# Transformer block: gated FFN, causal grouped-query attention with rotary embedding, second FFN

A Trainium2 kernel in raw Bass, and a series of changes to it. Each change is traced through the code, then its result is given.

The kernel runs a gated feed-forward phase, a projection to queries, keys and values, causal attention over 16 groups of four heads, an output projection and a second feed-forward phase. Each engine has its own program per phase, and semaphore waits order them. In attention TensorE follows one `ORDER` string per group: it interleaves score heads two units ahead in `s_ps`, maximum scores for the next groups in `m_ps`, transposes of the softmax shift, and value products in `o_ps`. VectorE reduces the maxima, GpSimd splits them into shift rows and masks the diagonal blocks, ScalarE takes the exponentials into five `probs` buffers, and SyncE moves rows and sums. The PSUM banks are listed anew for each phase, so the second feed-forward's `ffn2_xt_ps` lies on the banks of `m_ps[0]` and `m_ps[1]`.

## The inputs

The reference program's inputs, by name, type and shape:

~~~text
L0_attn_x: float32 [2, 1024, 256]
L0_attn_Wq: float32 [256, 256]
L0_attn_bq: float32 [256]
L0_attn_Wk: float32 [256, 64]
L0_attn_bk: float32 [64]
L0_attn_Wv: float32 [256, 64]
L0_attn_bv: float32 [64]
L0_attn_Wo: float32 [256, 256]
L0_attn_bo: float32 [256]
L0_ffn_w_gate: float32 [256, 1024]
L0_ffn_w_up: float32 [256, 1024]
L0_ffn_w_down: float32 [1024, 256]
~~~

## The kernel

This version passes the check below. Parts that the changes do not touch are left out, as marked.

~~~python
import concourse.bass as bass
from concourse import mybir
from collections import namedtuple
from contextlib import ExitStack
F32 = mybir.dt.float32
F32R = mybir.dt.float32r
BF16 = mybir.dt.bfloat16
ALU = mybir.AluOpType
ACT = mybir.ActivationFunctionType
P = 128
EPS = 1e-5
ROPE_BASE = 10000.0
MASKED = -1.0e30
LOWEST = -3.0e38
def wait_apart(engine, sem, value, passed):
    engine.wait_ge(sem, value)
    engine.sem_inc(passed, 1)
def make_identity(pool, ident, signal):
    pool.memset(ident[:], 0.0).then_inc(signal, 1)
    pool.wait_ge(signal, 1)
    pool.affine_select(out=ident[:], in_=ident[:], compare_op=ALU.not_equal, fill=1.0, base=0,
                       pattern=[[-1, P]], channel_multiplier=1).then_inc(signal, 1)
# ... lines 23 to 26 left out
    def _(pe):
        for phase in phases:
            phase.tensor(pe)
    @block.scalar
    def _(act):
        for phase in phases:
            phase.scalar(act)
    @block.vector
    def _(dve):
        for phase in phases:
            phase.vector(dve)
    @block.gpsimd
    def _(pool):
        for phase in phases:
            phase.gpsimd(pool)
    @block.sync
    def _(sp):
        for phase in phases:
            phase.sync(sp)
class Region:
    def __init__(self, nc, at):
        self.nc, self.at = nc, at
    def take(self, name, shape, dt, over=None):
        if over is not None:
            return self.nc.alloc_sbuf_tensor_at(name, shape, dt, offset=over)
        size = 2 if dt == BF16 else 4
        for n in shape[1:]:
            size *= n
        at = self.at
        self.at += -(-size // 32) * 32
        return self.nc.alloc_sbuf_tensor_at(name, shape, dt, offset=at)
class Homes:
    def __init__(self, usual, homes):
        self.usual, self.homes = usual, homes
    def take(self, name, shape, dt):
        return self.homes.get(name, self.usual).take(name, shape, dt)
def next_free(nc):
    return -(-nc.sbuf_base // 32) * 32
def banks(nc, groups):
    with ExitStack() as listed:
        return [[listed.enter_context(nc.psum_tensor(name, shape, F32)) for name, shape in group] for group in groups]
class NormedChunks:
    def __init__(self, nc, ctx, tag, x, ident, N, keep_all=False, region=None, xt_ps=None):
# ... lines 70 to 74 left out
        TPC, C, KT = self.TPC, self.C, self.KT
        def sb(name, shape, dt):
            if region is not None:
                return region.take(f"{tag}_{name}", shape, dt)
            return ctx.enter_context(nc.sbuf_tensor(f"{tag}_{name}", shape, dt))
        def sem(name):
            return ctx.enter_context(nc.semaphore(f"{tag}_{name}"))
# ... lines 82 to 90 left out
        self.xt_ps = xt_ps if xt_ps is not None else ctx.enter_context(nc.psum_tensor(f"{tag}_xt_ps", [P, KT, N], F32))
# ... lines 92 to 101 left out
    def kept(self, c, t, tiles=1):
        return bass.ds(c * self.TPC + t, tiles) if self.keep_all else slice(t, t + tiles)
    def x_tile(self, c, t):
        return self.x[:, bass.ds((c * self.TPC + t) % self.TILES, 1), :].rearrange("p a c -> p (a c)")
# ... lines 106 to 115 left out
    def exponents(self, pool):
        pool.memset(self.minus_half[:], -0.5).then_inc(self.var_ready, 1)
# ... lines 118 to 129 left out
    def transpose(self, pe, c):
        for t in range(self.TPC):
            pe.wait_ge(self.xn_ready, c * self.TPC + t + 1)
            for k in range(self.KT):
                last = pe.transpose(self.xt_ps[:, k, t * P:(t + 1) * P], self.xn[:, t, k * P:(k + 1) * P],
                                    self.ident[:])
        last.then_inc(self.xt_done, 1)
    def high_parts(self, act, c, k):
        act.wait_ge(self.xt_done, c + 1)
        act.activation(self.xt_hi[:, k, :], self.xt_ps[:, k, :], ACT.Copy).then_inc(self.hi_ready, 1)
    def low_parts(self, dve, c, k):
        dve.wait_ge(self.hi_ready, c * self.KT + k + 1)
        dve.tensor_tensor(self.xt_lo[:, k, :], self.xt_ps[:, k, :], self.xt_hi[:, k, :].bitcast(F32), ALU.subtract)\
           .then_inc(self.lo_ready, 1)
# ... lines 144 to 158 left out
class WeightLoads:
    def __init__(self, nc, ctx, tag, loads):
        self.loads = loads
        self.loaded = [ctx.enter_context(nc.semaphore(f"{tag}_loaded{n}")) for n in range(len(loads))]
        self.hi_ready = ctx.enter_context(nc.semaphore(f"{tag}_w_hi_ready"))
        self.ready = ctx.enter_context(nc.semaphore(f"{tag}_w_ready"))
    def high_parts(self, act, n):
        _, _, read, hi, _ = self.loads[n]
        act.wait_ge(self.loaded[n], 16)
        act.activation(hi, read, ACT.Copy).then_inc(self.hi_ready, 1)
    def low_parts(self, dve, n):
        _, _, read, hi, lo = self.loads[n]
        dve.wait_ge(self.hi_ready, n + 1)
        dve.tensor_tensor(lo, read, hi.bitcast(F32), ALU.subtract).then_inc(self.ready, 1)
    def load(self, sp, n):
        dram, tile, *_ = self.loads[n]
        sp.dma_start(tile, dram).then_inc(self.loaded[n], 16)
# ... lines 176 to 178 left out
def ffn_programs(nc, ctx, tag, x, weights, tiles, first_loads=None, out_rows=None, joined=None, follower=None):
    _, TILES, C = x.shape
    KT = C // P
    wg, wu, wd = weights
    BLKS = wd[0].shape[1]
    J = 4
    N = 512
    TPC = N // P
    CHUNKS = TILES // TPC
    SPARSIFY_STEPS = 10
    HALVES = 2
    TPH = TPC // HALVES
    LAST = (CHUNKS * BLKS - 1) * J
    assert BLKS == 2 and CHUNKS >= 3
    def sb(name, shape, dt):
        return tiles.region.take(f"{tag}_{name}", shape, dt)
    def sem(name):
        return ctx.enter_context(nc.semaphore(f"{tag}_{name}"))
# ... lines 197 to 226 left out
    def before(c, blk):
        return (c, 0) if blk else (c - 1, 1)
    def tensor(pe):
# ... lines 230 to 270 left out
        def last_down():
            for half in range(HALVES):
# ... lines 273 to 277 left out
                pe.drain().then_inc(y_done, 1)
        def stage(c, blk, hidden=True, multiply=True, first=False, more=True):
            for j in range(J):
                if hidden:
# ... lines 282 to 315 left out
    def scalar(act):
        def high_part(c, blk, j):
            if j == 0:
                act.wait_ge(hs_free, c * BLKS + blk + 1)
            act.wait_ge(hs_ready, (c * BLKS + blk) * J + j + 1)
            act.activation(hs_hi[:, blk, j, :], hs[:, j, :], ACT.Copy).then_inc(hi_ready, 1)
        def last_high_part(half, j):
            act.wait_ge(hs_ready, LAST + half * J + j + 1)
            cols = slice(half * TPH * P, (half + 1) * TPH * P)
            act.activation(hs_hi[:, BLKS - 1, j, cols], hs[:, j, cols], ACT.Copy).then_inc(hi_ready, 1)
        def stage(c, blk, hidden=True, sparse=True, more=True):
            for j in range(J):
                n = (c * BLKS + blk) * J + j + 1
# ... lines 329 to 360 left out
        if follower:
            act.wait_ge(w_loads.ready, len(w_loads.loads))
            follower.high_weights(act)
        for c in range(1, CHUNKS - 1):
# ... lines 365 to 372 left out
    def vector(dve):
# ... lines 374 to 376 left out
            def mark(instruction):
                instruction.then_inc(dve_step, 1)
            def wait_step(n):
                dve.wait_ge(dve_step, b * SPARSIFY_STEPS + n)
# ... lines 381 to 408 left out
        def low_part(blk, j):
            dve.wait_ge(hi_ready, LAST - J + j + 1)
            dve.tensor_tensor(hs_lo[:, blk, j, :], hs[:, j, :], hs_hi[:, blk, j, :].bitcast(F32), ALU.subtract).then_inc(lo_ready, 1)
        def last_keep(half, j):
            op, bound = (ALU.is_le, 0.0) if j % 2 else (ALU.is_ge, 1.0)
            dve.wait_ge(dve_step, (CHUNKS * BLKS - 1) * SPARSIFY_STEPS + 7 + j)
            cols = slice(half * TPH * P, (half + 1) * TPH * P)
            dve.scalar_tensor_tensor(out=hs[:, j, cols], in0=rank[:, j, cols], scalar=bound, in1=h[:, BLKS - 1, j, cols],
                                     op0=op, op1=ALU.mult).then_inc(hs_ready, 1)
        def last_low_part(half, j):
            dve.wait_ge(hi_ready, LAST + half * J + j + 1)
            cols = slice(half * TPH * P, (half + 1) * TPH * P)
            dve.tensor_tensor(hs_lo[:, BLKS - 1, j, cols], hs[:, j, cols], hs_hi[:, BLKS - 1, j, cols].bitcast(F32),
                              ALU.subtract).then_inc(lo_ready, 1)
        def last_add(half):
            dve.wait_ge(y_done, CHUNKS + half)
            tiles = slice(half * TPH, (half + 1) * TPH)
            rows = x[:, bass.ds((CHUNKS - 1) * TPC + half * TPH, TPH), :].rearrange("p t c -> p (t c)")
            dve.scalar_tensor_tensor(out=rows, in0=y_ps[:, tiles, :].rearrange("p t c -> p (t c)"), scalar=0.5, in1=rows,
                                     op0=ALU.mult, op1=ALU.add).then_inc(y_added, 1)
        def add_down(c):
            dve.wait_ge(y_done, c + 1)
            rows = x[:, bass.ds(c * TPC, TPC), :].rearrange("p t c -> p (t c)")
            dve.scalar_tensor_tensor(out=rows, in0=y_ps[:].rearrange("p t c -> p (t c)"), scalar=0.5, in1=rows,
                                     op0=ALU.mult, op1=ALU.add).then_inc(y_added, 1)
        def stage(c, blk, hidden=True, sparse=True, add=True, more=True, extra={}):
            for j in range(J):
                if hidden:
# ... lines 437 to 497 left out
    def gpsimd(pool):
# ... lines 499 to 506 left out
        if first_loads:
            make_identity(pool, normed.ident, x_loads.ident_ready)
            pool.wait_ge(x_loads.ident_ready, 2)
            pool.tensor_copy(x_loads.ident_bf[:], normed.ident[:]).then_inc(x_loads.ident_ready, 1)
        if not joined:
            normed.inverse_deviation(pool, 0)
# ... lines 513 to 520 left out
    def sync(sp):
# ... lines 522 to 528 left out
        if out_rows is not None:
            for n in range(CHUNKS - 1 + HALVES):
                sp.wait_ge(y_added, n + 1)
                half = n - CHUNKS + 1
                rows = bass.ds(n * TPC, TPC) if half < 0 else bass.ds((CHUNKS - 1) * TPC + half * TPH, TPH)
                sp.dma_start(out_rows[:, rows, :], x[:, rows, :]).then_inc(stored, 16)
            sp.wait_ge(stored, (CHUNKS - 1 + HALVES) * 16)
        if follower:
            sp.wait_ge(w_loads.ready, len(w_loads.loads))
    return Programs(tensor, scalar, vector, gpsimd, sync)
def qkv_programs(nc, ctx, x, normed, FIRST, w_raw, raw_loaded, bias_cols, bv_row, cos_t, sin_t, q_rows, k_rows, v, group_rows, region, qk_ps, hooks):
    N = 512
    B_T = x.shape[1] * P
    CHUNKS = B_T // N
    QM = 2
    UNITS = QM + 1
    _, KVH, _, HD = v.shape
    KV = KVH * HD
    def sb(name, shape, dt):
        return region.take(f"qkv_{name}", shape, dt)
    def sem(name):
        return ctx.enter_context(nc.semaphore(f"qkv_{name}"))
    TPC, KT = normed.TPC, normed.KT
# ... lines 552 to 554 left out
    T = group_rows.T
# ... lines 556 to 563 left out
    def first_scores(pe):
        hooks["first_scores"](pe)
    def first_maxima(dve):
        hooks["first_maxima"](dve)
# ... lines 568 to 577 left out
    PARTS = 2
    stored = group_rows.stored
    def unit(pe, c, u, more=True):
        n = FIRST + c
        if c:
# ... lines 583 to 604 left out
    def first_units(pe):
        pe.wait_ge(w_lo_ready, 1)
        unit(pe, 0, 0)
        values(pe, 0)
        unit(pe, 0, 1)
    def second_tiles(pe):
        pe.wait_ge(v_ready, 1)
        normed.transpose(pe, FIRST + 1)
# ... lines 613 to 621 left out
    def high_weights(act):
        act.wait_ge(raw_loaded, 16)
        act.activation(w_hi[:], w_raw, ACT.Copy).then_inc(w_hi_ready, 1)
    def low_weights(dve):
        dve.wait_ge(w_hi_ready, 1)
        dve.tensor_tensor(w_lo[:], w_raw, w_hi[:].bitcast(F32), ALU.subtract).then_inc(w_lo_ready, 1)
    def scalar(act):
        def high(c, u):
            n = c * UNITS + u
            act.wait_ge(turned_ready, n + 1)
            act.wait_ge(stored[u][0], 16 * c)
            act.activation(parts[:, u, 0, :], turned[:, u, :], ACT.Copy).then_inc(hi_ready, 1)
        def chunk(c, last=False):
            for u in range(UNITS):
# ... lines 636 to 646 left out
        chunk(CHUNKS - 1, last=True)
    def turn(dve, c, u):
        n = c * UNITS + u
        dve.wait_ge(qk_done, n + 1)
# ... lines 651 to 658 left out
    def take_values(dve, c):
        dve.wait_ge(v_done, c + 1)
        dve.tensor_tensor(v[:, :, bass.ds(c * TPC, TPC), :], v_ps.rearrange("p t (h d) -> p h t d", d=HD),
                          bv[:].rearrange("p (h d) -> p h d", d=HD)[:, :, None, :].to_broadcast([P, KVH, TPC, HD]),
                          ALU.add).then_inc(v_ready, 1)
    def first_half(dve, c):
        if c + 1 < CHUNKS:
            normed.normalise(dve, FIRST + c + 1)
        turn(dve, c, 0)
        take_values(dve, c)
# ... lines 669 to 678 left out
    def second_chunk(dve):
        normed.statistics(dve, FIRST + 1)
        dve.wait_ge(tables_loaded, 4 * 16)
        first_half(dve, 0)
    def vector(dve):
        second_half(dve, 0)
        for c in range(1, CHUNKS):
            first_half(dve, c)
            second_half(dve, c)
    def gpsimd(pool):
        def add_turned(c, u):
            pool.wait_ge(by_ready, c * UNITS + u + 1)
            pool.tensor_tensor(turned[:, u, :], by_cos[:, u, :], by_sin[:, u, :], ALU.add).then_inc(turned_ready, 1)
# ... lines 692 to 707 left out
    def sync(sp):
# ... lines 709 to 712 left out
        def store(c):
            tokens = bass.ds(c * N, N)
            for u in range(UNITS):
                for part, ready in enumerate((hi_ready, lo_ready)):
                    rows = (q_rows[u * P:(u + 1) * P, PARTS * part:PARTS * (part + 1), tokens] if u < QM
                            else k_rows[:, part::PARTS, tokens])
                    src = parts[:rows.shape[0], u, part, :].bitcast(F32)
                    sp.wait_ge(ready, c * UNITS + u + 1)
                    sp.dma_start(rows, src[:, None, :].to_broadcast([rows.shape[0], PARTS, N]))\
                      .then_inc(stored[u][part], 16)
        FIRST_BATCH = T // N
        for c in range(FIRST_BATCH):
            store(c)
        group_rows.wait_stored(sp, FIRST_BATCH)
        sp.wait_ge(group_rows.filled, 2)
        group_rows.load_m(sp, 0)
        for c in range(FIRST_BATCH, CHUNKS):
            store(c)
            if c == FIRST_BATCH:
                group_rows.copy_s(sp, 0)
                sp.wait_ge(group_rows.filled, 4)
                group_rows.load_m(sp, 1)
    def banks_free(pe, bank):
        if bank == "m":
            pe.wait_ge(v_ready, CHUNKS)
# ... lines 738 to 741 left out
class GroupRows:
    LOADS = 2
    LANE = 64
    def __init__(self, nc, ctx, region, q_rows, k_rows, T, HD):
        HEADS, KVH = q_rows.shape[0] // HD, k_rows.shape[0] // HD
# ... lines 747 to 756 left out
        self.filled = ctx.enter_context(nc.semaphore("rows_filled"))
        self.s_loaded = [ctx.enter_context(nc.semaphore(f"s_loaded{e}")) for e in range(2)]
        self.m_loaded = [ctx.enter_context(nc.semaphore(f"m_loaded{e}")) for e in range(2)]
        self.stored = [[ctx.enter_context(nc.semaphore(f"rows_stored{u}_{part}")) for part in range(2)] for u in range(3)]
    def wait_stored(self, sp, chunks):
        for sems in self.stored:
            for sem in sems:
                sp.wait_ge(sem, 16 * chunks)
    def fill_q(self, pool, e):
        pool.memset(self.q[e][:].rearrange("p h t -> p (h t)").bitcast(F32), 0.0).then_inc(self.filled, 1)
    def fill_k(self, pool, e):
        pool.memset(self.k[e][:].bitcast(F32), -1.0).then_inc(self.filled, 1)
# ... lines 769 to 780 left out
class Output:
    def __init__(self, nc, ctx, late, hole, x, wo_rows, inverse_rows, KVH, QPK, HD, T, N, y_banks):
        self.x, self.wo_rows, self.KVH, self.QPK, self.HD, self.T, self.N = x, wo_rows, KVH, QPK, HD, T, N
        _, TILES, C = x.shape
# ... lines 785 to 788 left out
        KT = self.KT
        assert QPK * 32 == P and KT == 2 and TILES * P == 2 * T
        tokens = TILES * P
        def sem(name):
            return ctx.enter_context(nc.semaphore(f"out_{name}"))
# ... lines 794 to 823 left out
    def direct(self, g):
        return g // self.KVH == 1 and g % self.KVH >= self.KVH // 2
    def stores(self, g):
        return sum(2 * self.QPK if self.direct(n) else self.QPK + 1 for n in range(g % 2, g + 1, 2))
    def wait_stored(self, engine, g, qc):
        engine.wait_ge(self.stored[g % 2][qc], 16 * self.stores(g))
    def columns(self, b, qc):
        return slice(b * self.T + qc * self.N, b * self.T + (qc + 1) * self.N)
    def den_row(self, b, k, qc):
        return (qc * self.HEADS + k * self.PER_K) if b == 0 else (self.QC * self.HEADS + qc * self.PER_K)
    def store(self, queue, sums, g, qc, numerators=True, denominators=True):
        b, head = g // self.KVH, g % self.KVH * self.QPK
        k, first = head // self.PER_K, head % self.PER_K
        cols, HD, stored = self.columns(b, qc), self.HD, self.stored[g % 2][qc]
        for h in range(self.QPK):
            rows = slice((first + h) * HD, (first + h + 1) * HD)
            if self.direct(g) and denominators:
                queue.dma_start(self.den[rows, k, cols], sums[qc][32 * h + HD:32 * h + 2 * HD]).then_inc(stored, 16)
            if numerators:
                queue.dma_start(self.num[rows, k, cols], sums[qc][32 * h:32 * h + HD]).then_inc(stored, 16)
        if not self.direct(g):
            row = self.den_row(b, k, qc) + first
            queue.dma_start(self.den_rows[row:row + self.QPK], sums[qc][HD:P:32]).then_inc(stored, 16)
# ... lines 847 to 869 left out
    def split(self, pool, n):
# ... lines 871 to 874 left out
        num, hi = self.num[:, k, cols], self.at_hi[:, k, cols]
        pool.tensor_tensor(num, num, self.den[:, k, cols], ALU.mult).then_inc(self.quotient_ready, 1)
        pool.wait_ge(self.quotient_ready, n + 1)
        pool.tensor_copy(hi, num).then_inc(self.hi_ready, 1)
        pool.wait_ge(self.hi_ready, n + 1)
        pool.tensor_tensor(self.at_lo[:, k, cols], num, hi.bitcast(F32), ALU.subtract).then_inc(self.lo_ready, 1)
    def split_weights(self, pool):
        pool.wait_ge(self.wo_loaded, 16)
# ... lines 883 to 892 left out
    def last_split(self, dve, qc):
        cols = self.columns(1, qc)
        num, hi = self.num[:, 1, cols], self.at_hi[:, 1, cols]
        dve.wait_ge(self.last_inverted, self.PIECES * (qc + 1))
        dve.tensor_tensor(num, num, self.den[:, 1, cols], ALU.mult).then_inc(self.last_quotient, 1)
        dve.wait_ge(self.last_quotient, qc + 1)
        dve.tensor_copy(hi, num).then_inc(self.last_hi_ready, 1)
        dve.wait_ge(self.last_hi_ready, qc + 1)
        dve.tensor_tensor(self.at_lo[:, 1, cols], num, hi.bitcast(F32), ALU.subtract).then_inc(self.last_lo_ready, 1)
    def project(self, pe, pair):
        b, qc = divmod(pair // 2, self.QC)
        if pair == 0:
            pe.wait_ge(self.wo_lo_ready, 1)
        pe.wait_ge(self.lo_ready, len(self.EARLY) if b else self.KT * (qc + 1))
        if b == 1:
            pe.wait_ge(self.last_lo_ready, qc + 1)
        if pair >= 2:
            pe.wait_ge(self.y_added, pair - 1)
        for half in range(2):
            rows = slice((2 * pair + half) * P, (2 * pair + half + 1) * P)
# ... lines 913 to 918 left out
        last.then_inc(self.y_done, 1)
    def add(self, dve, pair, x_biased):
        dve.wait_ge(x_biased, 2 * pair + 2)
        dve.wait_ge(self.y_done, pair + 1)
        rows = self.x[:, 2 * pair:2 * pair + 2, :].rearrange("p t c -> p (t c)")
        dve.tensor_tensor(rows, self.y_ps[pair % 2][:].rearrange("p t c -> p (t c)"), rows, ALU.add).then_inc(self.y_added, 1)
def attention_programs(nc, ctx, group_rows, v, region, s_ps, m_ps, o_ps, output, normed, ident_bf, x, bo_row, T, HD, earlier):
    q, k, m_loaded = group_rows.q, group_rows.k, group_rows.m_loaded
    s_lane, m_lane = group_rows.s_lane, group_rows.m_lane
    ROWS = group_rows.ROWS
    SHIFT = 2
    KVH = v.shape[1]
    B = x.shape[1] * P // T
    GROUPS = B * KVH
    QPK = group_rows.QPK
    KB = T // P
    N = 512
    QC = T // N
    TPC = N // P
    SCALE = 1.0 / float(HD) ** 0.5
    assert QPK == 4 and QC == 2 and GROUPS % 2 == 0 and ROWS + SHIFT <= group_rows.LANE
    S_UNITS = []
# ... lines 941 to 945 left out
    SU = len(S_UNITS)
    SPAN = [slice(min(at for *_, at in pieces), N) for _, pieces in S_UNITS]
    MASKS = [[at for kb, _, _, at in pieces if kb >= TPC * qc] for qc, pieces in S_UNITS]
    DIAGONAL = [u for u in range(SU) if MASKS[u]]
    CHUNK_FIRST = [[q for q, _ in S_UNITS].index(qc) for qc in range(QC)]
    CHUNK_LAST = [first - 1 for first in CHUNK_FIRST[1:]] + [SU - 1]
    M_UNITS = [(t, h, kc, min(N, (t + 1) * P - kc * N)) for t in range(KB) for kc in range(t // TPC + 1)
               for h in range(QPK)]
    MU = len(M_UNITS)
    MU_HALF = TPC * QPK
    def fills(half):
        of = {cols: [unit for unit in half if unit[3] == cols] for cols in (P, 2 * P, 3 * P, N)}
        whole = [[unit] for unit in of[N]]
        three_one = [list(pair) for pair in zip(of[3 * P], of[P])]
        twos = [list(pair) for pair in zip(of[2 * P][::2], of[2 * P][1::2])]
        shared = [three_one[0], twos[0], *three_one[1:3], twos[1], three_one[3]]
        narrow, count = len(shared), len(whole) + len(shared)
        for i in range(count):
            turn = i * narrow // count != (i + 1) * narrow // count
            yield (shared if turn else whole).pop(0)
    M_FILLS = [*fills(M_UNITS[:MU_HALF]), *fills(M_UNITS[MU_HALF:])]
    M_UNITS = [unit for fill in M_FILLS for unit in fill]
    FILL_AT = [i for i, fill in enumerate(M_FILLS) for _ in fill]
    FILL_FIRST = [FILL_AT.index(i) for i in range(len(M_FILLS))]
    FILL_LAST = [first + len(fill) - 1 for first, fill in zip(FILL_FIRST, M_FILLS)]
    COLUMNS = [slice(0, unit[3]) if unit is fill[0] else slice(N - unit[3], N) for fill in M_FILLS for unit in fill]
    assert len(M_UNITS) == MU and all(sum(unit[3] for unit in fill) == N for fill in M_FILLS)
    AHEAD = 2
    M_BANKS = 4
    S_BANKS = 3
    LAST = GROUPS - 1
    ORDER = ("smmmssvsmsmmsmvsmstmmsmssmvmsssmm"
             "mmsmvmsmsmsmvsmsmsmvsmsmmsvsmssms"
             "msmmmsmmsvssmmmsmvssmmmmtssmsmvsmm")
    FIRST_MAXIMA = 16
    FIRST_TURNS = (26, 11)
    LEAD_IN = 1
    FIRST_HEADS = (AHEAD + LEAD_IN) * QPK
    assert [ORDER.count(kind) for kind in "smtv"] == [SU * QPK, MU, QC, SU]
    def steps(g):
        count = dict.fromkeys("smtv", 0)
        for kind in ORDER:
            n = count[kind]
            count[kind] += 1
            if kind == "s":
                n += (g * SU + AHEAD) * QPK
                taken = not FIRST_HEADS <= n < GROUPS * SU * QPK
            elif kind == "m":
                n += (g + 1) * MU + FIRST_MAXIMA
                taken = n >= GROUPS * MU
            elif kind == "t":
                n += (g + 1) * QC
                taken = n >= GROUPS * QC
            else:
                n += g * SU
                taken = n < LEAD_IN
            if not taken:
                yield kind, n
    first_steps = [*(("m", n) for n in range(FIRST_TURNS[0])), ("t", 0), *(("m", n) for n in range(FIRST_TURNS[0], MU + FIRST_TURNS[1])),
                   ("t", 1), *(("m", n) for n in range(MU + FIRST_TURNS[1], MU + FIRST_MAXIMA))]
    RING = [step for step in first_steps + [step for g in range(GROUPS) for step in steps(g) if step[0] in "mt"]
            if step[0] == "t" or step[1] % MU in FILL_FIRST]
    RING_BANK = {step: i % M_BANKS for i, step in enumerate(RING)}
    BANK_USER = dict(zip(RING[M_BANKS:], RING))
    def turn_bank(n):
        return RING_BANK["t", n]
    def unit_bank(n):
        return RING_BANK["m", n - n % MU + FILL_FIRST[FILL_AT[n % MU]]]
    def sb(name, shape, dt):
        return region.take(f"att_{name}", shape, dt)
    def sem(name):
        return ctx.enter_context(nc.semaphore(f"att_{name}"))
    vs = [sb(f"vs{e}", [P, KB, 32], F32) for e in range(2)]
    probs = [sb(f"probs{i}", [P, QPK, N], F32) for i in range(5)]
# ... lines 1020 to 1046 left out
    o_taken = sem("o_taken")
    passed = sem("passed")
    x_biased = sem("x_biased")
    banks_free, v_ready = earlier
    WEIGHTS_AT = 2
    FIRST_SCORES = M_BANKS
    assert FIRST_SCORES in FILL_FIRST
    S_FROM = 38
    STAGE_AT = LEAD_IN
    assert FIRST_HEADS <= (MU - S_FROM + 1) // 2 + FIRST_TURNS[1]
    PAIR_AFTER = {1: 0, 2: 1, 5: 2, 6: 3}
    TURN_AFTER = 7
    INVERT = {GROUPS // 2 + 2: 0, GROUPS // 2 + 6: 1}
    INVERT_AT = (6, 12, 18, 24)
    SPLIT = {GROUPS // 2 + 3: (0, 1), GROUPS // 2 + 4: (2, 3), GROUPS // 2 + 6: (4, 5)}
    def wait_bank(pe, step):
        if step in BANK_USER:
            kind, n = BANK_USER[step]
            if kind == "m":
                pe.wait_ge(m_taken, n - n % MU + FILL_LAST[FILL_AT[n % MU]] + 1)
            else:
                pe.wait_ge(shift_t_ready, n + 1)
    def maximum_scores(pe, n):
        g, m = divmod(n, MU)
        t, h, kc, cols = M_UNITS[m]
        if m == 0:
            pe.wait_ge(m_loaded[g % 2], 16 * 2 * (g // 2 + 1))
        wait_bank(pe, ("m", n))
        pe.matmul(m_ps[unit_bank(n)][:, COLUMNS[m]], q[g % 2][m_lane, h, t * P:(t + 1) * P],
                      k[g % 2][m_lane, kc * N:kc * N + cols],
                  start=True, stop=True).then_inc(m_done, 1)
    def turn_shift(pe, n):
        pe.wait_ge(shift_ready, n + 1)
        wait_bank(pe, ("t", n))
        for t in range(TPC):
            last = pe.transpose(t_ps[turn_bank(n)][:, t * P:(t + 1) * P],
                                shift[n % QC][:, t, :, :].rearrange("p h s -> p (h s)"), ident_bf[:])
        last.then_inc(t_done, 1)
    def first_scores(pe):
        banks_free(pe, "m")
        for n in range(FIRST_SCORES):
            maximum_scores(pe, n)
    def tensor(pe):
        def s_head(n):
            g, u, h = n // (SU * QPK), n // QPK % SU, n % QPK
            qc, pieces = S_UNITS[u]
            if h == 0 and u == 0:
                pe.wait_ge(s_loaded[g % 2], 16 * 2 * (g // 2 + 1))
            if h == 0 and u in CHUNK_FIRST:
                pe.wait_ge(shift_loaded[qc], 16 * QPK * (g + 2 if g == LAST else g + 1))
            if n >= S_BANKS:
                pe.wait_ge(exp_done, n - S_BANKS + 1)
            lane = m_lane if g == LAST and h % 2 else s_lane
            for kb, q0, w, at in pieces:
                last = pe.matmul(s_ps[n % S_BANKS][:, at:at + w], k[g % 2][lane, kb * P:(kb + 1) * P],
                                 q[g % 2][lane, h, qc * N + q0:qc * N + q0 + w], start=True, stop=True)
            last.then_inc(s_done, 1)
        def value_unit(g, u):
            qc, pieces = S_UNITS[u]
            n = g * SU + u
            if u == 0:
                pe.wait_ge(v_staged, g + 1)
            if u in CHUNK_FIRST:
                pe.wait_ge(o_taken, QC * g + qc)
            pe.wait_ge(exp_done, QPK * (n + 1))
            if u in DIAGONAL:
                pe.wait_ge(masked, g * sum(map(len, MASKS)) + sum(map(len, MASKS[:u + 1])))
            for kb, q0, w, at in pieces:
                for h in range(QPK):
                    last = pe.matmul(o_ps[32 * h:32 * (h + 1), q0:q0 + w], vs[g % 2][:, kb, :],
                                     probs[u % len(probs)][:, h, at:at + w],
                                     start=(u in CHUNK_FIRST), stop=(u in CHUNK_LAST), skip_group_check=True)
            last.then_inc(pv_done, 1)
        def group(g):
            for kind, n in steps(g):
                if kind == "s":
                    s_head(n)
                elif kind == "m":
                    maximum_scores(pe, n)
                elif kind == "t":
                    turn_shift(pe, n)
                else:
                    u = n % SU
                    value_unit(g, u)
                    if g == LAST and u in PAIR_AFTER:
                        if PAIR_AFTER[u] == 0:
                            pe.wait_ge(m_taken, GROUPS * MU)
                            pe.wait_ge(shift_t_ready, GROUPS * QC)
                        output.project(pe, PAIR_AFTER[u])
                    if g == LAST and u == TURN_AFTER:
                        normed.transpose(pe, 0)
# ... lines 1138 to 1150 left out
        for u in range(LEAD_IN):
            value_unit(0, u)
        for g in range(GROUPS):
            group(g)
    def m_unit(dve, g, m):
        t, h, kc, n = M_UNITS[m]
        bank, at = unit_bank(g * MU + m), COLUMNS[m]
        top_of = maxima[:, h, t, kc:kc + 1]
        if m in FILL_FIRST:
            wait_apart(dve, m_done, g * MU + FILL_LAST[FILL_AT[m]] + 1, passed)
        if kc == t // TPC:
            dve.tensor_tensor_reduce(out=scratch[bank][:, at], in0=m_ps[bank][:, at], in1=causal[:, N - n:], scale=1.0,
                                     scalar=LOWEST, op0=ALU.add, op1=ALU.max, accum_out=top_of).then_inc(m_taken, 1)
        else:
            dve.tensor_reduce(top_of, m_ps[bank][:, at], mybir.AxisListType.X, ALU.max).then_inc(m_taken, 1)
    def first_maxima(dve):
        dve.memset(maxima[:], LOWEST).then_inc(passed, 1)
        dve.wait_ge(passed, 1)
        dve.wait_ge(masks_ready, 2)
        for m in range(FIRST_SCORES):
            m_unit(dve, 0, m)
    def vector(dve):
        def join_maxima(g):
            dve.wait_ge(m_taken, (g + 1) * MU)
            dve.wait_ge(shift_ready, QC * g)
            dve.tensor_reduce(top[:], maxima[:, :, TPC:, :].rearrange("p h t k -> p t h k"), mybir.AxisListType.X, ALU.max)\
                .then_inc(top_ready, 1)
        def group(g):
            for m in range(MU):
                if g and m == 0:
                    dve.wait_ge(shift_ready, QC * (g - 1) + 1)
                if g or m >= FIRST_SCORES:
                    m_unit(dve, g, m)
                if g in INVERT and m in INVERT_AT:
                    output.invert(dve, INVERT[g], INVERT_AT.index(m))
            join_maxima(g)
# ... lines 1187 to 1199 left out
    def scalar(act):
        def exponentials(n):
            u, h = n // QPK % SU, n % QPK
            if h == 0:
                act.wait_ge(pv_done, n // QPK + 1)
            act.wait_ge(s_done, n + 1)
            act.activation(probs[u % len(probs)][:, h, SPAN[u]], s_ps[n % S_BANKS][:, SPAN[u]], ACT.Exp,
                           scale=SCALE).then_inc(exp_done, 1)
        def take_shift(n):
            act.wait_ge(t_done, n + 1)
            act.wait_ge(shift_loaded[n % QC], 16 * QPK * (n // QC))
            act.activation(shift_t[n % QC], t_ps[turn_bank(n)], ACT.Copy).then_inc(shift_t_ready, 1)
        def take_sums(g, qc):
            act.wait_ge(pv_done, g * SU + CHUNK_LAST[qc] + 1 + len(probs))
            if g:
                output.wait_stored(act, g - 1, qc)
            act.activation(sums[qc][:], o_ps[:], ACT.Copy).then_inc(o_taken, 1)
        take_shift(0)
        for n in range(FIRST_HEADS):
# ... lines 1219 to 1231 left out
        take_sums(*ended.pop())
        act.wait_ge(o_taken, QC * GROUPS)
        output.store(act, sums, LAST, QC - 1, numerators=False)
    def gpsimd(pool):
        def mask(g, u):
            wait_apart(pool, exp_done, QPK * (g * SU + u + 1), passed)
            for at in MASKS[u]:
                blk = probs[u % len(probs)][:, :, at:at + P]
# ... lines 1240 to 1246 left out
        def add_bias(g):
            tile = x[:, g:g + 1, :].rearrange("p a c -> p (a c)")
            pool.tensor_tensor(tile, tile, bo[:], ALU.add).then_inc(x_biased, 1)
        def split_maxima(g, qc):
            if qc:
                pool.wait_ge(top_ready, g + 1)
                whole = top[:]
            else:
                pool.wait_ge(m_taken, g * MU + MU_HALF)
                whole = maxima[:, :, :TPC, 0].rearrange("p h t -> p t h")
            pool.tensor_copy(shift[qc][:, :, :, 0], whole).then_inc(high_ready, 1)
            pool.wait_ge(high_ready, QC * g + qc + 1)
            pool.tensor_tensor(shift[qc][:, :, :, 1], whole, shift[qc][:, :, :, 0], ALU.subtract)\
# ... lines 1260 to 1272 left out
        def group(g):
            for kind, n in steps(g):
                if kind == "s":
                    mask_behind(n)
                elif kind == "m" and n % MU == MU_HALF + 1:
                    split_maxima(n // MU, 0)
                elif kind == "m" and n % MU == MU - 1:
                    split_maxima(n // MU, 1)
                elif kind == "v" and n % SU == STAGE_AT and g < LAST:
                    pool.wait_ge(pv_done, g * SU + len(probs))
                    stage_values(g + 1)
        for e in range(2):
# ... lines 1285 to 1298 left out
    def before_groups(pool):
        pool.memset(causal[:], 0.0).then_inc(masks_ready, 1)
        pool.wait_ge(masks_ready, 1)
        pool.affine_select(out=causal[:, N - P:], in_=causal[:, N - P:], compare_op=ALU.is_ge, fill=MASKED, base=0,
                           pattern=[[-1, P]], channel_multiplier=1).then_inc(masks_ready, 1)
    def sync(sp):
        LOADS = group_rows.LOADS
        load_m = group_rows.load_m
        def load_shift(g, qc):
            sp.wait_ge(shift_t_ready, QC * g + qc + 1)
            for lane in (s_lane, m_lane) if g == LAST else (s_lane,):
                rows = slice(lane.start + ROWS, lane.start + ROWS + SHIFT)
                for h in range(QPK):
                    sp.dma_start(q[g % 2][rows, h, qc * N:(qc + 1) * N].bitcast(F32),
                                 shift_t[qc][h * SHIFT:(h + 1) * SHIFT, :].bitcast(F32)).then_inc(shift_loaded[qc], 16)
        def store_sums(g, qc):
            sp.wait_ge(o_taken, QC * g + qc + 1)
            output.store(sp, sums, g, qc, denominators=(g, qc) != (LAST, QC - 1))
        def next_m(g):
            sp.wait_ge(s_loaded[g % 2], 16 * LOADS * (g // 2 + 1))
            sp.wait_ge(m_done, MU * (g + 1))
            if g + 2 == KVH:
                group_rows.wait_stored(sp, GROUPS // KVH * QC)
            load_m(sp, g + 2)
        def group(g):
            if g < LAST:
                sp.wait_ge(s_done, QPK * SU * g)
                group_rows.copy_s(sp, g + 1)
                load_shift(g + 1, 0)
            store_sums(g, 0)
            if g < LAST:
                load_shift(g + 1, 1)
            if g + 1 in INVERT:
                output.store_inverse(sp, INVERT[g + 1])
            if g + 3 < GROUPS:
                next_m(g + 1)
            if g == WEIGHTS_AT:
                sp.dma_start(output.wo_raw[:], output.wo_rows).then_inc(output.wo_loaded, 16)
            if g + 1 in INVERT:
                output.spread(sp, INVERT[g + 1])
            store_sums(g, 1)
        sp.dma_start(bo[:], bo_row.partition_broadcast(P)).then_inc(bo_loaded, 16)
        load_shift(0, 0)
        load_shift(0, 1)
# ... lines 1343 to 1345 left out
    def take_bank(pe):
        pe.wait_ge(o_taken, GROUPS * QC)
    def y_free(pe):
        pe.wait_ge(output.y_added, len(PAIR_AFTER) * B)
    def project(pe, blk, j):
        pair = {(0, 0): 4, (0, 1): 5, (1, 1): 6, (1, 3): 7}.get((blk, j))
        if pair is not None:
            output.project(pe, pair)
    def fill(dve, blk, j):
        if (blk, j) == (0, 0):
            output.add(dve, 4, x_biased)
# ... lines 1357 to 1368 left out
    def tiles_ready(dve, c):
        dve.wait_ge(output.y_added, TPC // 2 * (c + 1))
    return Programs(tensor, scalar, vector, gpsimd, sync), before_groups, first_scores, first_maxima, (take_bank, y_free, project, fill, tiles_ready)
def build(nc, x_in, w_qkv, bias_cols, bv, w_o, bo, w_gate, w_up, w_down, cos_t, sin_t, out, HD=8, SPLIT=4):
    B, T, C = x_in.shape
    TILES = B * T // P
    HID = w_gate.shape[1]
    KT, BLKS, J = C // P, HID // 512, 4
    FIRST = 512 // P
    KV = bv.shape[0]
    KVH = KV // HD
    with ExitStack() as ctx:
        def sb(name, shape, dt, on=ctx):
            return on.enter_context(nc.sbuf_tensor(name, shape, dt))
# ... lines 1383 to 1391 left out
        q_rows = nc.dram_tensor("q_rows", [C, SPLIT, B * T], F32).ap()
        k_rows = nc.dram_tensor("k_rows", [KV, SPLIT, B * T], F32).ap()
        inverse_rows = nc.dram_tensor("inverse_rows", [3 * P // 4, HD, FIRST * P], F32).ap()
        N = FIRST * P
# ... lines 1396 to 1406 left out
            [("ffn1_y_ps", [P, FIRST, C])]])
        _, qk = banks(nc, [[("qkv_unused", [P, KT, N])],
                           [(f"qkv_{w}{u}", [P, N]) for u in range(3) for w in ("plain", "swapped")]])
        qk_ps = [qk[2 * u:2 * u + 2] for u in range(3)]
        m_ps, s_ps, (o_ps,) = banks(nc, [[(f"att_m_ps{i}", [P, N]) for i in range(4)], [(f"att_s_ps{i}", [P, N]) for i in range(3)],
                                         [("att_o_ps", [P, N])]])
        _, out_ps = banks(nc, [[("out_unused", [P, KT, N])], [(f"out_y_ps{i}", [P, 2, C]) for i in range(2)]])
        (xt2,), (y2,), (gate20, up20, gate21, up21) = banks(nc, [
            [("ffn2_xt_ps", [P, KT, N])], [("ffn2_y_ps", [P, FIRST, C])],
            [(f"ffn2_{w}{i}", [P, N]) for i in range(2) for w in ("gate", "up")]])
        kept = Region(nc, v_at)
        raw = Region(nc, above)
        raw_g, raw_u = (raw.take(f"raw_{n}", [P, BLKS, KT, 512], F32) for n in ("g", "u"))
# ... lines 1420 to 1431 left out
        qkv_raw_loaded = ctx.enter_context(nc.semaphore("qkv_raw_loaded"))
        x_loads = XLoads([(x[:, :FIRST], x_rows[:, :FIRST]), (x[:, FIRST:], x_rows[:, FIRST:])],
                         ctx.enter_context(nc.semaphore("ident_ready")), ident_bf,
# ... lines 1435 to 1448 left out
                               region=Homes(hole, {"ffn2_xn": m_hole, "ffn2_xt_hi": m_hole, "ffn2_xt_lo": m_hole}))
        late_hole = Region(nc, hole.at)
        att_region = Region(nc, above)
        late = Region(nc, late_at)
        output = Output(nc, ctx, late, hole, x, w_o.rearrange("(k p) n -> p k n", p=P), inverse_rows, KVH, C // HD // KVH, HD, T, N, out_ps)
        attention, before_groups, first_scores, first_maxima, hooks = attention_programs(
            nc, ctx, group_rows, v, att_region, s_ps, m_ps, o_ps, output, normed2, ident_bf, x, bo, T, HD, earlier)
        between["fills"] += [lambda pool: group_rows.fill_q(pool, 0),
                    lambda pool: (group_rows.fill_k(pool, 0), before_groups(pool)),
                    lambda pool: (group_rows.fill_q(pool, 1), group_rows.fill_k(pool, 1))]
        between["first_scores"], between["first_maxima"] = first_scores, first_maxima
        assert att_region.at <= late_at
        homes2 = Homes(s_hole, {**dict.fromkeys(("ffn2_silu", "ffn2_rank", "ffn2_both_low", "ffn2_tilt"), late_hole), "ffn2_hs": m_hole})
# ... lines 1462 to 1465 left out
def rope_tables(T, HD):
# ... lines 1467 to 1470 left out
    sin = np.repeat(np.sin(angles), 2, axis=1).T * np.tile(np.array([[-1.0], [1.0]], np.float32), (HD // 2, 1))
    return (np.ascontiguousarray(np.tile(cos, (P // HD, 1)), dtype=np.float32),
            np.ascontiguousarray(np.tile(sin, (P // HD, 1)), dtype=np.float32))
def swapped(a):
    return a.reshape(*a.shape[:-1], -1, 2)[..., ::-1].reshape(a.shape)
def kernel(**inputs):
# ... lines 1477 to 1481 left out
    B, T, C = x.shape
    HD = 8
# ... lines 1484 to 1493 left out
    args = [nc.dram_tensor(name, value.shape, mybir.dt.from_np(value.dtype), kind="ExternalInput").ap()
            for name, value in arrays.items()]
    out = nc.dram_tensor("out", x.shape, F32, kind="ExternalOutput").ap()
# ... lines 1497 to 1500 left out
~~~

## The check

Each version is built for the chip and then run in the instruction-level simulator with its race detector on. The run must end, and the outputs must be finite and agree with the reference within bounds. A version can fail by a data race (a PSUM bank conflict among them), a semaphore race, a deadlock, NaN or inf, wrong values, a read of memory that it has not written, or a refusal by the build. The simulator fills memory that was never written with NaN and refuses most reads of bytes that still belong to an earlier tile.

## Change 1, to the kernel above

~~~diff
--- before.py
+++ after.py
@@ -922,7 +922,7 @@
         dve.wait_ge(self.y_done, pair + 1)
         rows = self.x[:, 2 * pair:2 * pair + 2, :].rearrange("p t c -> p (t c)")
         dve.tensor_tensor(rows, self.y_ps[pair % 2][:].rearrange("p t c -> p (t c)"), rows, ALU.add).then_inc(self.y_added, 1)
-def attention_programs(nc, ctx, group_rows, v, region, s_ps, m_ps, o_ps, output, normed, ident_bf, x, bo_row, T, HD, earlier):
+def attention_programs(nc, ctx, group_rows, v, region, s_ps, m_ps, m_spare, o_ps, output, normed, ident_bf, x, bo_row, T, HD, earlier):
     q, k, m_loaded = group_rows.q, group_rows.k, group_rows.m_loaded
     s_lane, m_lane = group_rows.s_lane, group_rows.m_lane
     ROWS = group_rows.ROWS
@@ -1059,6 +1059,10 @@
     INVERT = {GROUPS // 2 + 2: 0, GROUPS // 2 + 6: 1}
     INVERT_AT = (6, 12, 18, 24)
     SPLIT = {GROUPS // 2 + 3: (0, 1), GROUPS // 2 + 4: (2, 3), GROUPS // 2 + 6: (4, 5)}
+    FIVE_FROM = (LAST * SU + AHEAD) * QPK
+    FIVE = [*m_spare, *(s_ps[(FIVE_FROM + i) % S_BANKS] for i in range(S_BANKS))]
+    def s_bank(n):
+        return s_ps[n % S_BANKS] if n < FIVE_FROM else FIVE[(n - FIVE_FROM) % len(FIVE)]
     def wait_bank(pe, step):
         if step in BANK_USER:
             kind, n = BANK_USER[step]
@@ -1094,11 +1098,16 @@
                 pe.wait_ge(s_loaded[g % 2], 16 * 2 * (g // 2 + 1))
             if h == 0 and u in CHUNK_FIRST:
                 pe.wait_ge(shift_loaded[qc], 16 * QPK * (g + 2 if g == LAST else g + 1))
-            if n >= S_BANKS:
+            if n == FIVE_FROM:
+                pe.wait_ge(m_taken, GROUPS * MU)
+                pe.wait_ge(shift_t_ready, GROUPS * QC)
+            elif n > FIVE_FROM + 1:
+                pe.wait_ge(exp_done, n - len(FIVE) + 1)
+            elif S_BANKS <= n < FIVE_FROM:
                 pe.wait_ge(exp_done, n - S_BANKS + 1)
             lane = m_lane if g == LAST and h % 2 else s_lane
             for kb, q0, w, at in pieces:
-                last = pe.matmul(s_ps[n % S_BANKS][:, at:at + w], k[g % 2][lane, kb * P:(kb + 1) * P],
+                last = pe.matmul(s_bank(n)[:, at:at + w], k[g % 2][lane, kb * P:(kb + 1) * P],
                                  q[g % 2][lane, h, qc * N + q0:qc * N + q0 + w], start=True, stop=True)
             last.then_inc(s_done, 1)
         def value_unit(g, u):
@@ -1203,7 +1212,7 @@
             if h == 0:
                 act.wait_ge(pv_done, n // QPK + 1)
             act.wait_ge(s_done, n + 1)
-            act.activation(probs[u % len(probs)][:, h, SPAN[u]], s_ps[n % S_BANKS][:, SPAN[u]], ACT.Exp,
+            act.activation(probs[u % len(probs)][:, h, SPAN[u]], s_bank(n)[:, SPAN[u]], ACT.Exp,
                            scale=SCALE).then_inc(exp_done, 1)
         def take_shift(n):
             act.wait_ge(t_done, n + 1)
@@ -1410,6 +1419,7 @@
         qk_ps = [qk[2 * u:2 * u + 2] for u in range(3)]
         m_ps, s_ps, (o_ps,) = banks(nc, [[(f"att_m_ps{i}", [P, N]) for i in range(4)], [(f"att_s_ps{i}", [P, N]) for i in range(3)],
                                          [("att_o_ps", [P, N])]])
+        m_spare = m_ps[:2]
         _, out_ps = banks(nc, [[("out_unused", [P, KT, N])], [(f"out_y_ps{i}", [P, 2, C]) for i in range(2)]])
         (xt2,), (y2,), (gate20, up20, gate21, up21) = banks(nc, [
             [("ffn2_xt_ps", [P, KT, N])], [("ffn2_y_ps", [P, FIRST, C])],
@@ -1452,7 +1462,7 @@
         late = Region(nc, late_at)
         output = Output(nc, ctx, late, hole, x, w_o.rearrange("(k p) n -> p k n", p=P), inverse_rows, KVH, C // HD // KVH, HD, T, N, out_ps)
         attention, before_groups, first_scores, first_maxima, hooks = attention_programs(
-            nc, ctx, group_rows, v, att_region, s_ps, m_ps, o_ps, output, normed2, ident_bf, x, bo, T, HD, earlier)
+            nc, ctx, group_rows, v, att_region, s_ps, m_ps, m_spare, o_ps, output, normed2, ident_bf, x, bo, T, HD, earlier)
         between["fills"] += [lambda pool: group_rows.fill_q(pool, 0),
                     lambda pool: (group_rows.fill_k(pool, 0), before_groups(pool)),
                     lambda pool: (group_rows.fill_q(pool, 1), group_rows.fill_k(pool, 1))]
~~~

The change sends the score heads from `FIVE_FROM` on through a rotation of five PSUM banks, `m_spare` being two of `m_ps`, and alters the waits in `s_head` to match. Two things are to be checked: whether each head's wait covers the last reader of its bank, and whether no head still uses the `m_spare` banks once `normed.transpose` writes `ffn2_xt_ps`.

`ORDER` holds 40 `s`, so `SU` is 10 and `FIVE_FROM` is (15 * 10 + 2) * 4 = 608. Heads 608 and 609 take `m_spare` behind `m_taken` 768 and `shift_t_ready` 32, which count every maximum and shift read. From 610 on, head n overwrites the bank of head n - 5, or first of exponential 605, 606 or 607. `pe.wait_ge(exp_done, n - len(FIVE) + 1)` covers each. The first place holds.

`ffn2_xt_ps` heads its `banks` list and spans two banks, those of `m_ps[:2]`. `normed.transpose(pe, 0)` follows `value_unit` 7 of group 15, which waits for `exp_done` 4 * 158 = 632. Heads 608 to 638 come before that unit, and head 638 waits for 634. Exponentials through 633 are thus ordered; the transpose adds only `xn_ready`.

Head 634 lies in `FIVE[26 % 5]`, which is `m_ps[1]`, and its exponential makes the count 635. The `k` = 1 transpose can write that bank while ScalarE reads it. Heads 638, on `m_ps[0]`, and 639, on `m_ps[1]`, are further faults, but exponential 638 comes after exponential 634 and PE issues head 639 after the transposes.

Verdict: it fails with a data race.

Result: the version failed with a data race.

~~~text
PsumBankConflict: PSUM bank conflict (core 0): PE WRITE(ffn2_xt_ps) and the earlier Activation READ(att_m_ps1) both use PSUM bank 1, partitions 0-31, and nothing orders them: the earlier instruction is Activation instruction #833 and engine PE is only synchronized with Activation instructions through #832. Two engines may not access one 2048-byte PSUM bank within the same 32-partition quadrant at the same time, reads included and whether or not their bytes overlap (here partitions 0-127 on Activation and 0-127 on PE): the bank is one single-ported RAM per partition and the hardware does not arbitrate. On trn2 the NEFF runs to completion and NRT reports TRAINIUM_NC_ERROR_TYPE_PSUM_COLLISION (NRT_EXEC_COMPLETED_WITH_ERR, code 1004), a colliding read can return corrupted data and a colliding Activation or DVE write is mostly dropped; measured for every pairing of a PE write, an Activation read or write and a DVE read or write in one block, clean across quadrants and across banks. Order the two with a semaphore wait, or put them on different banks. (neuron-cc's scheduler fences such pairs, in a pass concourse does not run; Tile serializes the accesses to each PSUM bank.)
[cut]
~~~

## Change 2, to the kernel above

~~~diff
--- before.py
+++ after.py
@@ -974,9 +974,9 @@
     M_BANKS = 4
     S_BANKS = 3
     LAST = GROUPS - 1
-    ORDER = ("smmmssvsmsmmsmvsmstmmsmssmvmsssmm"
-             "mmsmvmsmsmsmvsmsmsmvsmsmmsvsmssms"
-             "msmmmsmmsvssmmmsmvssmmmmtssmsmvsmm")
+    ORDER = ("msmssmvsmmmsmsvsmmsmtmsmmmssmsmvs"
+             "mmmssmsmvsmsmmsvmssmmsvmsmsmsvmsm"
+             "ssmmsssmvssmmmtmsvmmmssmsmvmsmssmm")
     FIRST_MAXIMA = 16
     FIRST_TURNS = (26, 11)
     LEAD_IN = 1
~~~

The change replaces the `ORDER` string, which interleaves score heads, maxima, shift turns and value units in each group, and leaves all else alone. Two things are to be checked: whether the work behind each `value_unit` wait on `exp_done` and `masked` can finish before that unit is issued, and whether each `turn_shift` follows every `maximum_scores` that its `shift_ready` depends on.

The new string holds 40 `s`, 48 `m`, 2 `t` and 10 `v`, so the assertion holds with `SU` 10. Group g starts with eight of its heads already issued; for group 0 its first four `s` and its first `v` have gone ahead as well. Value unit u waits for `exp_done` `QPK * (n + 1)`, so 4u - 4 `s` must stand before its `v`. The ten `v` have 3, 6, 12, 16, 19, 22, 25, 31, 34 and 37 `s` before them: in each case the unit's own heads plus five to eight more. The last of those waits for an exponential of unit u + 2 at most, whose `pv_done` wait, `len(probs)` ahead, needs value unit u - 3, issued earlier. `mask` waits for `QPK * (g * SU + u + 1)`, the same count, so `masked` needs no later head.

In group g the `m` number from 48(g + 1) + 16, and the `t` belong to group g + 1. The first `t`, letter 21, needs `split_maxima(g + 1, 0)`, which waits for `m_taken` 48(g + 1) + 16; those units all precede group g. GpSimd calls it at the second `m`, letter 3. The second `t` needs `join_maxima(g + 1)`, hence `m_taken` 48(g + 2), which the 32nd `m` completes at letter 66. This `t` is letter 81, behind 38 `m`. `RING` is built from `steps`, so the `m_ps` bank waits follow the new string. Both places hold.

Verdict: it passes the check.

Result: the version passed the check.

## Change 3, to the kernel above

~~~diff
--- before.py
+++ after.py
@@ -922,7 +922,7 @@
         dve.wait_ge(self.y_done, pair + 1)
         rows = self.x[:, 2 * pair:2 * pair + 2, :].rearrange("p t c -> p (t c)")
         dve.tensor_tensor(rows, self.y_ps[pair % 2][:].rearrange("p t c -> p (t c)"), rows, ALU.add).then_inc(self.y_added, 1)
-def attention_programs(nc, ctx, group_rows, v, region, s_ps, m_ps, o_ps, output, normed, ident_bf, x, bo_row, T, HD, earlier):
+def attention_programs(nc, ctx, group_rows, v, region, s_ps, m_ps, m_spare, o_ps, output, normed, ident_bf, x, bo_row, T, HD, earlier):
     q, k, m_loaded = group_rows.q, group_rows.k, group_rows.m_loaded
     s_lane, m_lane = group_rows.s_lane, group_rows.m_lane
     ROWS = group_rows.ROWS
@@ -1059,6 +1059,15 @@
     INVERT = {GROUPS // 2 + 2: 0, GROUPS // 2 + 6: 1}
     INVERT_AT = (6, 12, 18, 24)
     SPLIT = {GROUPS // 2 + 3: (0, 1), GROUPS // 2 + 4: (2, 3), GROUPS // 2 + 6: (4, 5)}
+    FIVE_HEADS = range((LAST * SU + AHEAD) * QPK, (LAST * SU + TURN_AFTER + 1) * QPK)
+    s_all = [*s_ps, *m_spare]
+    S_BANK, S_USER = [], []
+    last_user = {bank: bank - S_BANKS if bank < S_BANKS else -2 * S_BANKS + bank for bank in range(len(s_all))}
+    for n in range(GROUPS * SU * QPK):
+        bank = min(range(len(s_all) if n in FIVE_HEADS else S_BANKS), key=last_user.get)
+        S_BANK.append(bank)
+        S_USER.append(last_user[bank])
+        last_user[bank] = n
     def wait_bank(pe, step):
         if step in BANK_USER:
             kind, n = BANK_USER[step]
@@ -1203,7 +1212,7 @@
             if h == 0:
                 act.wait_ge(pv_done, n // QPK + 1)
             act.wait_ge(s_done, n + 1)
-            act.activation(probs[u % len(probs)][:, h, SPAN[u]], s_ps[n % S_BANKS][:, SPAN[u]], ACT.Exp,
+            act.activation(probs[u % len(probs)][:, h, SPAN[u]], s_all[S_BANK[n]][:, SPAN[u]], ACT.Exp,
                            scale=SCALE).then_inc(exp_done, 1)
         def take_shift(n):
             act.wait_ge(t_done, n + 1)
@@ -1410,6 +1419,7 @@
         qk_ps = [qk[2 * u:2 * u + 2] for u in range(3)]
         m_ps, s_ps, (o_ps,) = banks(nc, [[(f"att_m_ps{i}", [P, N]) for i in range(4)], [(f"att_s_ps{i}", [P, N]) for i in range(3)],
                                          [("att_o_ps", [P, N])]])
+        m_spare = m_ps[:2]
         _, out_ps = banks(nc, [[("out_unused", [P, KT, N])], [(f"out_y_ps{i}", [P, 2, C]) for i in range(2)]])
         (xt2,), (y2,), (gate20, up20, gate21, up21) = banks(nc, [
             [("ffn2_xt_ps", [P, KT, N])], [("ffn2_y_ps", [P, FIRST, C])],
@@ -1452,7 +1462,7 @@
         late = Region(nc, late_at)
         output = Output(nc, ctx, late, hole, x, w_o.rearrange("(k p) n -> p k n", p=P), inverse_rows, KVH, C // HD // KVH, HD, T, N, out_ps)
         attention, before_groups, first_scores, first_maxima, hooks = attention_programs(
-            nc, ctx, group_rows, v, att_region, s_ps, m_ps, o_ps, output, normed2, ident_bf, x, bo, T, HD, earlier)
+            nc, ctx, group_rows, v, att_region, s_ps, m_ps, m_spare, o_ps, output, normed2, ident_bf, x, bo, T, HD, earlier)
         between["fills"] += [lambda pool: group_rows.fill_q(pool, 0),
                     lambda pool: (group_rows.fill_k(pool, 0), before_groups(pool)),
                     lambda pool: (group_rows.fill_q(pool, 1), group_rows.fill_k(pool, 1))]
~~~

The change builds a table, `S_BANK`, that adds two `m_ps` banks to the score banks for the heads in `FIVE_HEADS`, and has `exponentials` read through it. Two things are to be checked: whether `exponentials` reads for every head the bank that `s_head` wrote, and whether the `exp_done` wait in `s_head` covers the last reader of the bank it overwrites.

`S_BANK[n]` equals n % 3 until `FIVE_HEADS` begins at (15 * 10 + 2) * 4 = 608, with `SU` 10 from the 40 `s` of `ORDER`. There banks 3 and 4 have the lowest `last_user`, so heads 608 and 609 map to `m_spare`. Head 610 maps to bank 2, last used by 605. `s_head` still writes `s_ps[n % S_BANKS]`: heads 608, 609 and 610 go to `s_ps[2]`, `s_ps[0]` and `s_ps[1]`. Exponential 608 therefore reads `m_ps[0]`, and exponential 610 reads `s_ps[2]`. The first place fails, which makes values wrong.

Head 611 writes `s_ps[611 % 3]`, `s_ps[2]`, after `pe.wait_ge(exp_done, n - S_BANKS + 1)`, a wait for 609 that covers exponentials 0 to 608. The latest reader of that bank is now exponential 610, which starts once `s_done` is 611 and is two past the count. PE can write the bank while ScalarE reads it, which the PSUM page of the Trainium skill calls a collision. The race detector meets this at head 611; the outputs are compared only after the run.

Verdict: it fails with a data race.

Result: the version failed with a data race.

~~~text
PsumBankConflict: PSUM bank conflict (core 0): PE WRITE(att_s_ps2) and the earlier Activation READ(att_s_ps2) both use PSUM bank 6, partitions 0-31, and nothing orders them: the earlier instruction is Activation instruction #808 and engine PE is only synchronized with Activation instructions through #806. Two engines may not access one 2048-byte PSUM bank within the same 32-partition quadrant at the same time, reads included and whether or not their bytes overlap (here partitions 0-127 on Activation and 0-127 on PE): the bank is one single-ported RAM per partition and the hardware does not arbitrate. On trn2 the NEFF runs to completion and NRT reports TRAINIUM_NC_ERROR_TYPE_PSUM_COLLISION (NRT_EXEC_COMPLETED_WITH_ERR, code 1004), a colliding read can return corrupted data and a colliding Activation or DVE write is mostly dropped; measured for every pairing of a PE write, an Activation read or write and a DVE read or write in one block, clean across quadrants and across banks. Order the two with a semaphore wait, or put them on different banks. (neuron-cc's scheduler fences such pairs, in a pass concourse does not run; Tile serializes the accesses to each PSUM bank.)
[cut]
~~~

## Change 4, to the kernel above

~~~diff
--- before.py
+++ after.py
@@ -922,7 +922,7 @@
         dve.wait_ge(self.y_done, pair + 1)
         rows = self.x[:, 2 * pair:2 * pair + 2, :].rearrange("p t c -> p (t c)")
         dve.tensor_tensor(rows, self.y_ps[pair % 2][:].rearrange("p t c -> p (t c)"), rows, ALU.add).then_inc(self.y_added, 1)
-def attention_programs(nc, ctx, group_rows, v, region, s_ps, m_ps, o_ps, output, normed, ident_bf, x, bo_row, T, HD, earlier):
+def attention_programs(nc, ctx, group_rows, v, region, s_ps, m_ps, m_spare, o_ps, output, normed, ident_bf, x, bo_row, T, HD, earlier):
     q, k, m_loaded = group_rows.q, group_rows.k, group_rows.m_loaded
     s_lane, m_lane = group_rows.s_lane, group_rows.m_lane
     ROWS = group_rows.ROWS
@@ -1059,6 +1059,15 @@
     INVERT = {GROUPS // 2 + 2: 0, GROUPS // 2 + 6: 1}
     INVERT_AT = (6, 12, 18, 24)
     SPLIT = {GROUPS // 2 + 3: (0, 1), GROUPS // 2 + 4: (2, 3), GROUPS // 2 + 6: (4, 5)}
+    FIVE_HEADS = range((LAST * SU + AHEAD) * QPK, (LAST * SU + TURN_AFTER + 1) * QPK)
+    s_all = [*s_ps, *m_spare]
+    S_BANK, S_USER = [], []
+    last_user = {bank: bank - S_BANKS if bank < S_BANKS else -2 * S_BANKS + bank for bank in range(len(s_all))}
+    for n in range(GROUPS * SU * QPK):
+        bank = min(range(len(s_all) if n in FIVE_HEADS else S_BANKS), key=last_user.get)
+        S_BANK.append(bank)
+        S_USER.append(last_user[bank])
+        last_user[bank] = n
     def wait_bank(pe, step):
         if step in BANK_USER:
             kind, n = BANK_USER[step]
@@ -1094,11 +1103,14 @@
                 pe.wait_ge(s_loaded[g % 2], 16 * 2 * (g // 2 + 1))
             if h == 0 and u in CHUNK_FIRST:
                 pe.wait_ge(shift_loaded[qc], 16 * QPK * (g + 2 if g == LAST else g + 1))
-            if n >= S_BANKS:
-                pe.wait_ge(exp_done, n - S_BANKS + 1)
+            if S_USER[n] >= 0:
+                pe.wait_ge(exp_done, S_USER[n] + 1)
+            elif S_BANK[n] >= S_BANKS:
+                pe.wait_ge(m_taken, GROUPS * MU)
+                pe.wait_ge(shift_t_ready, GROUPS * QC)
             lane = m_lane if g == LAST and h % 2 else s_lane
             for kb, q0, w, at in pieces:
-                last = pe.matmul(s_ps[n % S_BANKS][:, at:at + w], k[g % 2][lane, kb * P:(kb + 1) * P],
+                last = pe.matmul(s_all[S_BANK[n]][:, at:at + w], k[g % 2][lane, kb * P:(kb + 1) * P],
                                  q[g % 2][lane, h, qc * N + q0:qc * N + q0 + w], start=True, stop=True)
             last.then_inc(s_done, 1)
         def value_unit(g, u):
@@ -1203,7 +1215,7 @@
             if h == 0:
                 act.wait_ge(pv_done, n // QPK + 1)
             act.wait_ge(s_done, n + 1)
-            act.activation(probs[u % len(probs)][:, h, SPAN[u]], s_ps[n % S_BANKS][:, SPAN[u]], ACT.Exp,
+            act.activation(probs[u % len(probs)][:, h, SPAN[u]], s_all[S_BANK[n]][:, SPAN[u]], ACT.Exp,
                            scale=SCALE).then_inc(exp_done, 1)
         def take_shift(n):
             act.wait_ge(t_done, n + 1)
@@ -1410,6 +1422,7 @@
         qk_ps = [qk[2 * u:2 * u + 2] for u in range(3)]
         m_ps, s_ps, (o_ps,) = banks(nc, [[(f"att_m_ps{i}", [P, N]) for i in range(4)], [(f"att_s_ps{i}", [P, N]) for i in range(3)],
                                          [("att_o_ps", [P, N])]])
+        m_spare = m_ps[:2]
         _, out_ps = banks(nc, [[("out_unused", [P, KT, N])], [(f"out_y_ps{i}", [P, 2, C]) for i in range(2)]])
         (xt2,), (y2,), (gate20, up20, gate21, up21) = banks(nc, [
             [("ffn2_xt_ps", [P, KT, N])], [("ffn2_y_ps", [P, FIRST, C])],
@@ -1452,7 +1465,7 @@
         late = Region(nc, late_at)
         output = Output(nc, ctx, late, hole, x, w_o.rearrange("(k p) n -> p k n", p=P), inverse_rows, KVH, C // HD // KVH, HD, T, N, out_ps)
         attention, before_groups, first_scores, first_maxima, hooks = attention_programs(
-            nc, ctx, group_rows, v, att_region, s_ps, m_ps, o_ps, output, normed2, ident_bf, x, bo, T, HD, earlier)
+            nc, ctx, group_rows, v, att_region, s_ps, m_ps, m_spare, o_ps, output, normed2, ident_bf, x, bo, T, HD, earlier)
         between["fills"] += [lambda pool: group_rows.fill_q(pool, 0),
                     lambda pool: (group_rows.fill_k(pool, 0), before_groups(pool)),
                     lambda pool: (group_rows.fill_q(pool, 1), group_rows.fill_k(pool, 1))]
~~~

The change assigns score heads to banks through `S_BANK` and `S_USER`, adding two `m_ps` banks for the heads in `FIVE_HEADS`, in both `s_head` and `exponentials`. Two things are to be checked: whether each head's wait covers the last reader of its bank, and whether every exponential reading the `m_spare` banks is done before `normed.transpose` writes `ffn2_xt_ps`.

`S_BANK[n]` is n % 3 and `S_USER[n]` is n - 3 up to head 607, so those waits are unchanged. `FIVE_HEADS` is 608 to 631. Heads 608 and 609 take `m_spare` with negative `S_USER`, so they wait for `m_taken` 768 and `shift_t_ready` 32, the last reads of `m_ps` by VectorE and ScalarE. The last maxima and both turns of group 15 are PE steps of group 14, and head 608 is the first head step of group 15, so PE has issued all that these counts need. Head 610 takes `s_ps[2]` after exponential 605, waiting for 606; the five banks then rotate. Heads 632, 633 and 634 return to `s_ps[1]`, `s_ps[2]` and `s_ps[0]`, waiting for 628, 631 and 632, one past the users 627, 630 and 631. `s_head` and `exponentials` both index `s_all[S_BANK[n]]`, so the first place holds.

The last heads on `m_spare` are 628 and 629. `normed.transpose(pe, 0)` follows `value_unit` 7 of group 15, which waits for `exp_done` 4 * 158 = 632, hence for exponentials 0 to 631. Head 639 is issued after the transposes, but it lies in `s_ps`. PE matmuls complete in program order, as the TensorE page of the Trainium skill states, so `ffn2_xt_ps` is written onto free banks.

Verdict: it passes the check.

Result: the version passed the check.
